# A change to a kernel

A Trainium2 kernel in raw Bass. Each change is traced through the code before it is run; then its result is given, and at the end why.

## The inputs

From the reference program:

~~~python
kernel_name = 'mk_macaron_d2_jaxref_r8_87f0fd'
~~~

The reference program's inputs, by name, type and shape:

~~~text
L0_attn_x: float32 [8, 256, 128]
L0_attn_ocr_context: float32 [4, 256, 128]
L0_attn_Wq: float32 [128, 128]
L0_attn_bq: float32 [128]
L0_attn_Wk: float32 [128, 128]
L0_attn_bk: float32 [128]
L0_attn_Wv: float32 [128, 128]
L0_attn_bv: float32 [128]
L0_attn_Wo: float32 [128, 128]
L0_attn_bo: float32 [128]
L0_attn_ocr_bias: float32 [128]
L0_ffn_Win: float32 [128, 64]
L0_ffn_bin_: float32 [64]
L0_ffn_W1: float32 [64, 16]
L0_ffn_b1: float32 [64, 16]
L0_ffn_W2: float32 [64, 16]
L0_ffn_b2: float32 [64]
L0_ffn_Wout: float32 [64, 128]
L0_ffn_bout: float32 [128]
L1_attn_W_dq: float32 [64, 128]
L1_attn_W_uq: float32 [128, 64]
L1_attn_W_dkv: float32 [64, 128]
L1_attn_W_uk: float32 [128, 64]
L1_attn_W_uv: float32 [128, 64]
L1_attn_W_o: float32 [128, 128]
L1_ffn_w_gate: float32 [352, 128]
L1_ffn_w_up: float32 [352, 128]
L1_ffn_w_down: float32 [128, 352]
~~~

## The kernel

This version passes the check below. Parts that the changes do not touch are left out, as marked.

~~~python
import numpy as np
import concourse.bass as bass
from concourse import mybir
from contextlib import ExitStack
B, S, D = 8, 256, 128
P = 128
H, HD = 16, 8
NT = B * S // P
M, INNER = 64, 16
KVL, QL = 64, 64
FI = 352
BLK = 16
NPART = 3
NQK = NPART * NPART * HD
NST = NQK + NPART
EPS = 1e-5
BAND = 2
# ... lines 18 to 24 stand in the diff
TIE_DOWN = 1.0 - 2.0 ** -22
PACKED = [("bin2", 1), ("w1", INNER), ("b1", INNER), ("w2", INNER), ("b2", 1), ("win", M), ("wout", D), ("bout", D),
          ("wqT", D), ("wkT", D), ("wvT", D), ("woT", D), ("bq", 1), ("ocr", 1), ("bk", 1), ("bv", D), ("bo", D),
          ("wuk", KVL), ("wuv", KVL), ("lwoT", D), ("wdn", FI)]
PACKED64 = [("wdq", D), ("wuqT", D), ("wdkv", D)]
PK_FFN = sum(w for _, w in PACKED[:8])
def build(nc, A, out_d):
    f32, bf16, i32 = mybir.dt.float32, mybir.dt.bfloat16, mybir.dt.int32
    ALU, ACT, AX = mybir.AluOpType, mybir.ActivationFunctionType, mybir.AxisListType
    ctx = ExitStack()
    sems = {}
    def sem(name):
        if name not in sems:
            sems[name] = ctx.enter_context(nc.semaphore(name))
        return sems[name]
    with ctx:
        def sb(name, shape, dt=f32):
            return ctx.enter_context(nc.sbuf_tensor(name, shape, dt))
        psum = ctx.enter_context(nc.psum_tensor("psum", [P, 8, 512], f32))
        bank = [psum[:, i] for i in range(8)]
        x = sb("x", [P, NT, D])
        ident = sb("ident", [P, P])
# ... lines 47 to 59 left out
            return tensor[:, lo:lo + dict(layout)[name]]
        bin2, w1, b1, w2, b2, win, wout, bout = (packed(pk, PACKED, k) for k in ("bin2", "w1", "b1", "w2", "b2", "win", "wout", "bout"))
        nb1 = sb("nb1", [P, INNER])
# ... lines 63 to 69 stand in the diff
        wdq, wuqT, wdkv = (packed(pk64, PACKED64, k) for k in ("wdq", "wuqT", "wdkv"))
        bqs = sb("bqs", [D, 1])
        wq1 = sb("wq1", [D, D])
        wq1T = sb("wq1T", [D, D])
        keffT = sb("keffT", [KVL, D])
        veff = sb("veff", [KVL, D])
        wk1 = sb("wk1", [D, D])
        wv1 = sb("wv1", [D, D])
        wgn = sb("wgn", [P, 3, D])
        wun = sb("wun", [P, 3, D])
        wgT = sb("wgT", [D, FI])
        wuT = sb("wuT", [D, FI])
        wdT = sb("wdT", [P, 3, D])
        def two(name, shape, dt=f32):
            return [sb(f"{name}{i}", shape, dt) for i in range(2)]
        stat = two("stat", [P, 4, 6])
        mv = two("mv", [P, 4, 2])
        carrier = sb("carrier", [P, 1])
        veps = two("veps", [P, 4])
        rstd = two("rstd", [P, 4])
        xn = two("xn", [P, 4, D])
        xT = two("xT", [D, 512])
# ... lines 92 to 97 stand in the diff
        q_dram = nc.dram_tensor("q_dram", (2, B, NPART, NPART, HD, H, S), bf16).ap()
        k_dram = nc.dram_tensor("k_dram", (2, B, NPART, HD, H, S), bf16).ap()
        v_all = sb("v_all", [P, NT, H, HD])
        v_b = two("v_b", [P, 2, H, 32])
        qst = [sb(f"qst{i}", [NST, HH, S], bf16) for i in range(4)]
        kst = [sb(f"kst{i}", [NST, HH, S], bf16) for i in range(4)]
        nm3 = two("nm3", [P, HH, 3])
        nm = two("nm", [P, HH, 2])
        nmr = sb("nmr", [P, HH * 2])
        nmb = sb("nmb", [P, NPART, HH * 2], bf16)
        nmp = two("nmp", [P, NPART, 32])
        nmT = two("nmT", [NPART * 32, P], bf16)
        pexp = [h_sb[0][:, 4 * i:4 * i + 4].rearrange("p (e a) c -> p e (a c)", e=2) for i in range(4)]
        ou = two("ou", [P, 2, 2, P])
        rsum = sb("rsum", [P, 2, HH, 1])
        o_sb = two("o_sb", [P, 2, H, HD])
        oT = sb("oT", [D, 2, P])
        def quant_buffers(tag, width):
            return {k: sb(f"{tag}_{k}", [P, width]) for k in "vptq"} | \
                   {k: sb(f"{tag}_{k}", [P, width // BLK]) for k in ("am", "sc", "rr", "rs")}
        hbuf = quant_buffers("hb", 2 * FI)
        xbuf = quant_buffers("xb", 2 * D)
        fx_q = two("fx_q", [P, 2 * D])
        fxT = two("fxT", [D, 2 * P])
        sg = sb("sg", [P, 2, FI])
        hh = sb("hh", [P, 2, FI])
        hq = two("hq", [P, 2, FI])
        hT = two("hT", [P, 3, 2 * P])
        block = ctx.enter_context(nc.Block())
        def wait(eng, name, value):
            if isinstance(value, int) and value <= 0:
                return
            eng.wait_ge(sem(name), value)
        def step(eng, which, ph, k):
            for name, v in ph["entry"].get((which, k), []):
                eng.wait_ge(sem(name), v)
            if which in ph:
                ph[which](eng, k + ph["first"], k % 2, lambda lag: 0 <= k - lag < ph["n"])
# ... lines 136 to 142 left out
        def ln_stats(dve, nu, par, lo, nt, ready):
            wait(dve, *ready)
            wait(dve, "ln_xn", nu)
            for t in range(nt):
                last = nc.vector.bn_stats(stat[par][:, t], x[:, bass.ds(lo + t, 1)].rearrange("p a d -> p (a d)"))
            last.then_inc(sem("ln_stat"), 1)
            dve.wait_ge(sem("ln_stat"), nu + 1)
            nc.vector.memset(carrier[:], 0.0)
            for t in range(nt):
                last = nc.vector.bn_aggr(mv[par][:, t], stat[par][:, t])
            last.then_inc(sem("ln_mv"), 1)
            dve.wait_ge(sem("ln_mv"), nu + 1)
            nc.vector.tensor_scalar(veps[par][:, 0:nt], mv[par][:, 0:nt, 1], EPS, None, ALU.add).then_inc(sem("ln_veps"), 1)
        def ln_norm(dve, nu, par, lo, nt, readers):
            dve.wait_ge(sem("ln_rstd"), nu + 1)
            for name, v in readers:
                wait(dve, name, v)
            for t in range(nt):
                last = nc.vector.tensor_scalar(xn[par][:, t], x[:, bass.ds(lo + t, 1)].rearrange("p a d -> p (a d)"),
                                               mv[par][:, t, 0:1], rstd[par][:, t:t + 1], ALU.subtract, ALU.mult)
            last.then_inc(sem("ln_xn"), 1)
        def ln_pool(pool, nu, par, nt):
            pool.wait_ge(sem("ln_veps"), nu + 1)
            nc.gpsimd.tensor_tensor(rstd[par][:, 0:nt], veps[par][:, 0:nt], mhalf[:, 0:nt], ALU.pow).then_inc(sem("ln_rstd"), 1)
        def xT_pe(pe, nu, tu, par):
            pe.wait_ge(sem("ln_xn"), nu + 1)
            wait(pe, "xT_copied", tu)
            for t in range(4):
                last = nc.tensor.transpose(bank[0][:, t * P:(t + 1) * P], xn[par][:, t], ident[:])
            last.then_inc(sem("xT_ps"), 1)
        def xT_act(act, tu, par, reader, count):
            act.wait_ge(sem("xT_ps"), tu + 1)
            wait(act, reader, count)
            nc.scalar.activation(xT[par][:], bank[0], ACT.Copy).then_inc(sem("xT_copied"), 1)
        def bias_pool(pool, lo, nt, bias, ready, value, done):
            pool.wait_ge(sem(ready), value)
# ... lines 179 to 185 stand in the diff
                nc.tensor.matmul(bank[1][0:M, 0:256], win[:], xT[par][:, 0:256], start=True, stop=True)
                nc.tensor.matmul(bank[1][M:P, 0:256], win[:], xT[par][:, 256:512], start=True, stop=True).then_inc(sem("f_sps"), 1)
            def pe_g(pe, u, par, js):
                if js[0] == 0:
                    wait(pe, "f_g", u - 1)
# ... lines 191 to 200 stand in the diff
                wait(pe, "f_x", u - 1)
                for t in range(4):
                    r = slice(M * (t // 2), M * (t // 2) + M)
                    last = nc.tensor.matmul(bank[4 + 2 * par + t // 2][:, (t % 2) * P:(t % 2) * P + P], g_sb[par][r, (t % 2) * P:(t % 2) * P + P],
                                            wout[r, :], start=True, stop=True)
                last.then_inc(sem("f_ops"), 1)
            def pe_body(pe, k, par, there):
# ... lines 208 to 218 stand in the diff
                    u = k
# ... lines 220 to 226 stand in the diff
                        nc.scalar.activation(h_sb[par][:, j], s_sb[par][:], ACT.Relu, bias=b1[:, j:j + 1], scale=w1[:, j:j + 1]).then_inc(sem("f_ha"), 1)
                if there(1):
# ... lines 229 to 256 stand in the diff
                if there(1) and k - 1 in quantise:
                    weight_pool(pool, quantise[k - 1])
                if there(0):
                    bias_pool(pool, 4 * (k - f0), 4, hbout, "ln_xn", k + (nu0 - f0) + 1, "f_xb")
            return dict(pe=pe_body, act=act_body, dve=dve_body, pool=pool_body, first=f0, n=4, entry=entry)
        NSAVE = 16 * 2 * (NPART + 1)
        def proj_phase(inst, nu0, tu0, x_ready, entry, prepare):
            p0, l0 = 4 * inst, inst == 0
            wq, wk, wv = (wqT, wkT, wvT) if l0 else (wq1, wk1, wv1)
            def pe_qkv(pe, u, par):
                pe.wait_ge(sem("xT_copied"), u + (tu0 - p0) + 1)
# ... lines 268 to 274 left out
                last.then_inc(sem("p_vps"), 1)
# ... lines 276 to 291 left out
            def act_second(act, u, par, which, tag):
                act.wait_ge(sem(f"p_{tag}r"), u + 1)
                nc.scalar.activation(parts[which][par][:, :, 1], qk_r[which][:], ACT.Copy).then_inc(sem(f"p_{tag}2"), 1)
            def split_first(eng, ops, u, par, which, tag):
                eng.wait_ge(sem(f"p_{tag}f"), u + 1)
                wait(eng, f"p_{tag}parts", u)
                ops.tensor_tensor(qk_r[which][:], qk_f[which][par][:], parts[which][par][:, :, 0], ALU.subtract).then_inc(sem(f"p_{tag}r"), 1)
            def split_second(eng, ops, u, par, which, tag):
                eng.wait_ge(sem(f"p_{tag}2"), u + 1)
                ops.tensor_tensor(parts[which][par][:, :, 2], qk_r[which][:], parts[which][par][:, :, 1], ALU.subtract).then_inc(sem(f"p_{tag}parts"), 1)
            def sp_save(sp, u, par):
                sp.wait_ge(sem("p_qparts"), u + 1)
                sp.wait_ge(sem("p_kparts"), u + 1)
                for e in range(2):
                    el = bass.ds(2 * (u - p0) + e, 1)
                    for j in range(NPART):
                        sp.dma_start(q_dram[inst, el, :, j].rearrange("a i d h t -> (a d h) i t"), parts[0][par][:, e]).then_inc(sem(f"p_dram{par}"), 16)
                    sp.dma_start(k_dram[inst, el].rearrange("a j d h t -> (a d h) j t"), parts[1][par][:, e]).then_inc(sem(f"p_dram{par}"), 16)
            def dve_v(dve, u, par):
                dve.wait_ge(sem("p_vps"), u + 1)
                for t in range(4):
                    dst = v_all[:, bass.ds(4 * (u - p0) + t, 1)].rearrange("p a h d -> p (a h) d")
# ... lines 314 to 319 left out
            def pe_body(pe, k, par, there):
                if there(1):
                    pe_qkv(pe, k - 1, 1 - par)
                if there(0):
                    xT_pe(pe, k + (nu0 - p0), k + (tu0 - p0), par)
                for n in prepare.get(k - p0, []):
                    pe_prepare(pe, n)
            def act_body(act, k, par, there):
                if there(1):
                    act_first(act, k - 1, 1 - par, 0, "q")
                    act_first(act, k - 1, 1 - par, 1, "k")
                if there(0):
                    xT_act(act, k + (tu0 - p0), par, "p_vps", k - 1)
                for n in prepare.get(k - p0, []):
                    act_prepared(act, n)
                if there(1):
                    act_second(act, k - 1, 1 - par, 0, "q")
                    act_second(act, k - 1, 1 - par, 1, "k")
# ... lines 338 to 363 left out
        def attn_phase(inst):
# ... lines 365 to 369 left out
            def sp_stack(sp, qd, slot):
                bpar = slot // 2
                el = bass.ds(2 * (qd - q0) + bpar, 1)
                wait(sp, "a_pv", PR * 4 * qd + PR * (slot - 3))
                hs = slice(heads(slot), heads(slot) + HH)
                sp.dma_start(qst[slot][0:NQK], q_dram[inst, el, :, :, :, hs].rearrange("a i j d h t -> (a i j d) h t")).then_inc(sem(f"a_stack{slot}"), 16)
                for i in range(NPART):
                    r = slice(i * NPART * HD, (i + 1) * NPART * HD)
                    sp.dma_start(kst[slot][r], k_dram[inst, el, :, :, hs].rearrange("a j d h t -> (a j d) h t")).then_inc(sem(f"a_stack{slot}"), 16)
# ... lines 379 to 381 left out
            def sp_rows(sp, qd, slot):
                sp.wait_ge(sem("a_nTc"), 4 * qd + (slot + 1))
                for i in range(NPART):
                    sp.dma_start(qst[slot][NQK + i:NQK + i + 1].rearrange("o h (t q) -> o h t q", q=P),
                                 nmT[slot % 2][32 * i:32 * i + 2 * HH, :]).then_inc(sem(f"a_row{slot}"), 16)
            def pe_scores(pe, qd, slot, p):
                if p == 0:
                    pe.wait_ge(sem(f"a_stack{slot}"), NSTACK * (qd + 1))
                for e in range(2):
                    h = 2 * p + e
                    wait(pe, "a_max", HH * 4 * qd + (HH * slot + h - 1))
# ... lines 393 to 442 left out
            def pe_ouT(pe, qd, slot):
                pe.wait_ge(sem("a_ou"), 4 * qd + (slot + 1))
                wait(pe, "a_o", 4 * qd + slot)
# ... lines 446 to 451 left out
            def pe_maxT(pe, qd, slot):
                pe.wait_ge(sem("a_nmp"), 4 * qd + (slot + 1))
                wait(pe, "a_nTc", 4 * qd + slot)
                wait(pe, "a_o", 4 * qd + (slot - 2))
                if l0 and slot % 2 == 0:
                    wait(pe, "a_y", 2 * qd + (slot // 2) - 1)
                nc.tensor.transpose(bank[3][0:NPART * 32, 0:P], nmp[slot % 2][:].rearrange("p i r -> p (i r)"), ident[:]).then_inc(sem("a_nT"), 1)
            def pe_oT(pe, qd, bpar):
                pe.wait_ge(sem("a_o"), 4 * qd + (2 * bpar + 2))
# ... lines 461 to 474 left out
            def act_maxT(act, qd, slot):
                act.wait_ge(sem("a_nT"), 4 * qd + (slot + 1))
                wait(act, f"a_row{(slot - 2) % 4}", NROW * (qd + (1 if slot >= 2 else 0)))
                nc.scalar.activation(nmT[slot % 2][:], bank[3][0:NPART * 32, 0:P], ACT.Copy).then_inc(sem("a_nTc"), 1)
            def act_ou(act, qd, slot):
                act.wait_ge(sem("a_pv"), PR * 4 * qd + PR * (slot + 1))
                wait(act, "a_ouT", 4 * qd + (slot - 1))
                nc.scalar.activation(ou[slot % 2][:].rearrange("p g t q -> p (g t q)"), bank[2], ACT.Copy).then_inc(sem("a_ou"), 1)
            def act_oT(act, qd, bpar):
                act.wait_ge(sem("a_oT"), 2 * qd + (bpar + 1))
                wait(act, "a_yps", 2 * qd + bpar)
                nc.scalar.activation(oT[:].rearrange("d t q -> d (t q)"), bank[3][:, 0:2 * P], ACT.Copy).then_inc(sem("a_oTc"), 1)
            def dve_max(dve, qd, slot, p):
                for e in range(2):
                    h = 2 * p + e
                    dve.wait_ge(sem("a_s"), HH * 4 * qd + (HH * slot + h + 1))
                    if l0:
                        nc.vector.tensor_reduce(nm[slot % 2][:, h], bank[e].rearrange("p (t k) -> p t k", t=2), AX.X, ALU.max,
                                                negate=True).then_inc(sem("a_max"), 1)
                    else:
                        nc.vector.tensor_reduce(nm3[slot % 2][:, h], bank[e][:, 0:3 * P].rearrange("p (t k) -> p t k", t=3), AX.X, ALU.max,
                                                negate=True).then_inc(sem("a_max"), 1)
            def dve_split(dve, qd, slot):
                u = 4 * qd + slot
                dve.wait_ge(sem("a_max"), HH * 4 * qd + HH * (slot + 1))
# ... lines 500 to 506 left out
                nc.vector.tensor_tensor(nmr[:], m, nmb[:, 0], ALU.subtract).then_inc(sem("a_n2"), 1)
# ... lines 508 to 510 left out
                nc.vector.tensor_tensor(nmb[:, 2], nmr[:], nmb[:, 1], ALU.subtract).then_inc(sem("a_n4"), 1)
                dve.wait_ge(sem("a_n4"), u + 1)
                wait(dve, "a_nT", u - 1)
                nc.vector.tensor_copy(nmp[slot % 2][:, :, 0:2 * HH], nmb[:]).then_inc(sem("a_nmp"), 1)
            def dve_norm(dve, qd, slot):
                u = 4 * qd + slot
                dve.wait_ge(sem("a_ouT"), 4 * qd + (slot + 1))
                wait(dve, "a_o", u)
# ... lines 519 to 526 left out
                nc.vector.tensor_tensor(o_sb[slot // 2][:, :, heads(slot):heads(slot) + HH], ps[:, :, :, 0:HD],
                                        rsum[:].to_broadcast([P, 2, HH, HD]), ALU.mult).then_inc(sem("a_o"), 1)
            def dve_y(dve, qd, bpar):
                dve.wait_ge(sem("a_yps"), 2 * qd + (bpar + 1))
                xs = tiles(4 * (qd - q0) + 2 * bpar, 2)
                nc.vector.tensor_tensor(xs, bank[3][:, 0:2 * P].rearrange("p (t d) -> p t d", t=2), xs, ALU.add).then_inc(sem("a_y"), 1)
            def pool_x(pool, qd, bpar):
                pool.wait_ge(sem("a_o"), 4 * qd + (2 * bpar + 2))
                xs = tiles(4 * (qd - q0) + 2 * bpar, 2)
                nc.gpsimd.tensor_tensor(xs, xs, o_sb[bpar][:].rearrange("p t h d -> p t (h d)"), ALU.add).then_inc(sem("a_x"), 1)
# ... lines 537 to 619 left out
            def quad(eng, which, n, beside):
# ... lines 621 to 623 left out
                elif n == 1:
# ... lines 625 to 631 left out
            def back(eng, which):
# ... lines 633 to 644 left out
                        act_oT(eng, q0 + 3, 1)
                    if which == "dve":
                        dve_y(eng, q0 + 3, 1)
# ... lines 648 to 654 stand in the diff
                return t.rearrange("p (b k) -> p b k", k=BLK)
            am, sc, rr, rs = (bf[k][:, 0:nb] for k in ("am", "sc", "rr", "rs"))
            v, p, t, q = (bf[k][:, 0:width] for k in "vptq")
            if n == 1:
                wait(dve, f"{tag}s", count - 1)
            if n > 0:
                dve.wait_ge(sem(f"{tag}{n - 1}"), count)
            if n == 0:
                ins = nc.vector.tensor_reduce(am, blocks(src), AX.X, ALU.max, apply_absolute_value=True)
            elif n == 1:
                ins = nc.vector.tensor_scalar(sc, am, 1.0 / 6.0, 1e-12, ALU.mult, ALU.max)
            elif n == 2:
                ins = nc.vector.reciprocal(rr, sc)
            elif n == 3:
                ins = nc.vector.tensor_scalar(rs, rr, TIE_DOWN, None, ALU.mult)
            elif n == 4:
                return
# ... lines 672 to 682 stand in the diff
            pool.wait_ge(sem(f"{tag}3"), count)
            nc.gpsimd.tensor_tensor(bf["v"][:, 0:width].rearrange("p (b k) -> p b k", k=BLK), src.rearrange("p (b k) -> p b k", k=BLK),
# ... lines 685 to 694 stand in the diff
            d0 = 8 * inst
            def pe_f(pe, u, par):
                pe.wait_ge(sem("xqs"), u + 1)
                wait(pe, "d_xT", u)
                for t in range(2):
                    last = nc.tensor.transpose(bank[0][:, t * P:(t + 1) * P], fx_q[par][:, t * D:(t + 1) * D], ident[:])
                last.then_inc(sem("d_xTps"), 1)
                pe.wait_ge(sem("d_xT"), u + 1)
                for t in range(2):
                    wait(pe, "d_sg", 2 * u + t - 1)
                    nc.tensor.matmul(bank[1 + t][:, 0:FI], fxT[par][:, t * P:(t + 1) * P], wgT[:], start=True, stop=True).then_inc(sem("d_gps"), 1)
                    wait(pe, "d_h", 2 * u + t - 1)
# ... lines 707 to 720 stand in the diff
                                                start=(c == 0), stop=(c == 2))
                last.then_inc(sem("d_ops"), 1)
            def act_f(act, u, par):
                act.wait_ge(sem("d_xTps"), u + 1)
                wait(act, "d_ups", 2 * u - 2)
                nc.scalar.activation(fxT[par][:], bank[0][:, 0:2 * P], ACT.Copy).then_inc(sem("d_xT"), 1)
                for t in range(2):
                    act.wait_ge(sem("d_gps"), 2 * u + (t + 1))
                    wait(act, "d_h", 2 * u + t - 1)
                    nc.scalar.activation(sg[:, t], bank[1 + t][:, 0:FI], ACT.Silu).then_inc(sem("d_sg"), 1)
            def act_o(act, u, par):
                act.wait_ge(sem("d_hTps"), u + 1)
                wait(act, "d_ops", u)
                nc.scalar.activation(hT[par][:, 0:2].rearrange("p c t -> p (c t)"), bank[5], ACT.Copy)
# ... lines 735 to 785 stand in the diff
            return t[:].rearrange("j (h d) -> j d h", d=HD)
        products = [(wq1, wdq, by_width(wuqT), 0),
                    (wq1T, wuqT[:], by_width(wdq), 0),
# ... lines 789 to 792 left out
        def pe_prepare(pe, n):
            if n >= len(products):
                return pe_transpose(pe, n)
            dst, lhsT, rhs, needs = products[n]
            wait(pe, "c_pc", max(needs, n - 1))
            nc.tensor.matmul(bank[6 + n % 2][0:dst.shape[0], 0:D], lhsT, rhs, start=True, stop=True).then_inc(sem("c_pe"), 1)
        def act_prepared(act, n):
# ... lines 800 to 802 left out
            dst = products[n][0]
            nc.scalar.activation(dst[:], bank[6 + n % 2][0:dst.shape[0], 0:D], ACT.Copy).then_inc(sem("c_pc"), 1)
        weights = ((wgn[:].rearrange("p c k -> p (c k)"), 3 * D), (wun[:].rearrange("p c k -> p (c k)"), 3 * D), (wdn[:], FI))
        def weight_step(dve, c, n):
            src, width = weights[c]
            if n == 0:
                dve.wait_ge(sem("in_w"), NLOAD)
            quant_step(dve, n, src, width, hbuf, "hq", c + 1)
        def weight_pool(pool, c):
            src, width = weights[c]
            quant_v_pool(pool, src, width, hbuf, "hq", c + 1)
            quant_pool(pool, src, width, hbuf, "hq", c + 1, [])
        def pe_transpose(pe, n):
# ... lines 816 to 819 left out
            for b in range(3):
                if c < 2:
                    last = nc.tensor.transpose(out[:, b * P:b * P + KB[b]], (wgn, wun)[c][0:KB[b], b], ident[0:KB[b], 0:KB[b]])
                else:
                    last = nc.tensor.transpose(out[0:KB[b], b * P:(b + 1) * P], wdn[:, b * P:b * P + KB[b]], ident[:])
            last.then_inc(sem("c_pe"), 1)
        def act_transposed(act, n):
            c = n - len(products)
            ps = bank[6 + n % 2]
            if c < 2:
                nc.scalar.activation((wgT, wuT)[c][:], ps[:, 0:FI], ACT.Copy).then_inc(sem("c_pc"), 1)
# ... lines 831 to 839 stand in the diff
                g.affine_select(out=mask_f2[:], in_=mask_f[:], compare_op=ALU.is_ge, fill=NEG, base=0,
                                pattern=[[1, P]], channel_multiplier=-1).then_inc(sem("c_m"), 1)
                eng.wait_ge(sem("c_m"), 2)
                g.affine_select(out=mask_f[:], in_=mask_f[:], compare_op=ALU.is_ge, fill=NEG, base=0,
                                pattern=[[-1, P]], channel_multiplier=1).then_inc(sem("c_m"), 1)
                eng.wait_ge(sem("c_b"), 1)
                g.affine_select(out=band_f[:], in_=band_f[:], compare_op=ALU.is_ge, fill=0.0, base=0,
                                pattern=[[1, P + 2 * BAND]], channel_multiplier=-1).then_inc(sem("c_b"), 1)
# ... lines 848 to 862 stand in the diff
            if which == "dve":
                eng.wait_ge(sem("c_b"), 3)
                eng.wait_ge(sem("c_m"), 3)
                nc.vector.tensor_copy(identb[:], ident[:])
# ... lines 867 to 870 left out
                nc.vector.tensor_tensor(bqs[:], bq[:], ocr[:], ALU.add).then_inc(sem("c_q"), 1)
                eng.wait_ge(sem("c_q"), 1)
                nc.vector.tensor_scalar(bqs[:], bqs[:], QSCALE, None, ALU.mult).then_inc(sem("c_q"), 1)
# ... lines 874 to 877 left out
        ffn_a = ffn_phase(0, 0, 0, lambda t: (f"in_x{t}", 16), {}, {1: 0, 2: 1, 3: 2})
        proj_a = proj_phase(0, 4, 4, lambda t: ("f_x", t + 1),
                            {("pe", 1): [("f_x", 3)],
                             ("pe", 2): [("f_x", 4)]},
                            {2: (0, 1, 2), 3: (3, 4, 5), 4: (6, 7, 8)})
        attn_a = attn_phase(0)
        ffn_b = ffn_phase(1, 8, 8, lambda t: ("a_y", 2 * (t + 1)),
# ... lines 885 to 897 stand in the diff
                    step(eng, which, ph, k)
            def both(ph, lo, hi, then):
                for k in range(lo, hi):
                    step(eng, which, ph, k)
                    step(eng, which, then, k - lo)
            def next_ffn(slot):
# ... lines 904 to 919 stand in the diff
            attn_a["prefetch"](eng, which)
            run(proj_a, 4, 6)
            attention(attn_a, next_ffn)
            if which in ("pe", "act"):
                step(eng, which, ffn_b, 0)
            run(ffn_b, 1, 4)
# ... lines 926 to 939 stand in the diff
            sp.dma_start(x[:, 0:4], xv[:, 0:4]).then_inc(sem("in_x0"), 16)
            sp.dma_start(pk[:, 0:PK_FFN], A["packed"][:, 0:PK_FFN]).then_inc(sem("in_f"), 16)
            for c in range(1, 4):
                sp.dma_start(x[:, 4 * c:4 * c + 4], xv[:, 4 * c:4 * c + 4]).then_inc(sem(f"in_x{c}"), 16)
            sp.dma_start(pk[:, PK_FFN:], A["packed"][:, PK_FFN:]).then_inc(sem("in_w"), 16)
            sp.dma_start(pk64[:], A["packed64"]).then_inc(sem("in_w"), 16)
            sp.wait_ge(sem("c_wz"), 2)
            for dst, name in ((wgn, "L1_ffn_w_gate"), (wun, "L1_ffn_w_up")):
                sp.dma_start(dst[:, 0:2], A[name][0:2 * P].rearrange("(c p) k -> p c k", p=P)).then_inc(sem("in_w"), 16)
                sp.dma_start(dst[0:FI - 2 * P, 2], A[name][2 * P:FI]).then_inc(sem("in_w"), 16)
            program(sp, "sp")
            ov = out_d.rearrange("b (t p) d -> p (b t) d", p=P)
            for c in range(4):
                sp.wait_ge(sem("d_x"), 8 + 2 * (c + 1))
                sp.dma_start(ov[:, 4 * c:4 * c + 4], x[:, 4 * c:4 * c + 4]).then_inc(sem("out"), 16)
            sp.wait_ge(sem("out"), 4 * 16)
        NLOAD = 16 * (2 + 4)
        @block.gpsimd
        def _(pool):
            g = nc.gpsimd
            g.memset(ident[:], 0.0).then_inc(sem("c_z"), 1)
            pool.wait_ge(sem("c_z"), 1)
            g.affine_select(out=ident[:], in_=ident[:], compare_op=ALU.not_equal, fill=1.0, base=0,
# ... lines 963 to 970 left out
        def _(dve):
            v = nc.vector
            dve.wait_ge(sem("c_id"), 1)
# ... lines 974 to 980 stand in the diff
            v.tensor_reduce(b2s[:], w2b1[:, HA:INNER], AX.X, ALU.add).then_inc(sem("c_v"), 1)
            dve.wait_ge(sem("c_v"), 2)
            v.tensor_tensor(b2e[:], b2[:], b2s[:], ALU.add).then_inc(sem("c_small"), 1)
# ... lines 984 to 994 left out
def pack(inputs):
    def two(a):
        return np.concatenate([a, a], axis=0)
# ... lines 998 to 1002 left out
    have = dict(
        bin2=two(g["L0_ffn_bin_"][:, None]), w1=two(g["L0_ffn_W1"]), b1=two(g["L0_ffn_b1"]), w2=two(g["L0_ffn_W2"]),
# ... lines 1005 to 1021 left out
    return run(nc, [arrays], core_ids=[0]).results[0]["out_x"]
~~~

## The check

Each version is built for the chip and then run in the instruction-level simulator with its race detector on. The run must end, and the outputs must be finite and agree with the reference within bounds. A version can fail by a data race, a semaphore race, a deadlock, NaN or inf, wrong values, a read of memory that it has not written, or a refusal by the build. The simulator fills memory that was never written with NaN and refuses most reads of bytes that still belong to an earlier tile.

## Change 1, to the kernel above

~~~diff
--- before.py
+++ after.py
@@ -18,7 +18,8 @@
 BAND_UNIT = 10.0
 QSCALE = BAND_UNIT / HD ** 0.5
 HH = H // 2
-HA = 6
+HA = 9
+HP = 11
 NEG = -1e30
 ROUND = 1.5 * 2.0 ** 22
 EXP_BITS = 0x7F800000
@@ -63,7 +64,7 @@
         w2b1 = sb("w2b1", [P, INNER])
         b2s = sb("b2s", [P, 1])
         b2e = sb("b2e", [P, 1])
-        dw2 = sb("dw2", [P, INNER, P])
+        dw2 = sb("dw2", [P, HP, P])
         hbout = sb("hbout", [P, D])
         wqT, wkT, wvT, woT, bq, ocr, bk, bv, bo = (packed(pk, PACKED, k) for k in ("wqT", "wkT", "wvT", "woT", "bq", "ocr", "bk", "bv", "bo"))
         wuk, wuv, lwoT, wdn = (packed(pk, PACKED, k) for k in ("wuk", "wuv", "lwoT", "wdn"))
@@ -92,6 +93,8 @@
         s_sb = two("s_sb", [P, 256])
         h_sb = two("h_sb", [P, INNER, 256])
         g_sb = two("g_sb", [P, 256])
+        hv = two("hv", [P, 256])
+        hsum = two("hsum", [P, 256])
         qk_f = [two("q_f", [D, 2, S]), two("k_f", [D, 2, S])]
         qk_r = [sb("q_r", [D, 2, S]), sb("k_r", [D, 2, S])]
         parts = [two("q_parts", [D, 2, NPART, S], bf16), two("k_parts", [D, 2, NPART, S], bf16)]
@@ -179,7 +182,6 @@
             nc.gpsimd.tensor_tensor(tiles(lo, nt), tiles(lo, nt), bias[:].unsqueeze(1).to_broadcast([P, nt, D]), ALU.add).then_inc(sem(done), 1)
         def ffn_phase(inst, nu0, tu0, x_ready, entry, quantise={}):
             f0 = 4 * inst
-            nd = INNER - HA
             def pe_s(pe, u, par):
                 pe.wait_ge(sem("xT_copied"), u + (tu0 - f0) + 1)
                 wait(pe, "f_s", u)
@@ -191,10 +193,13 @@
                 for j in js:
                     if j < HA:
                         pe.wait_ge(sem("f_ha"), u * HA + (j + 1))
+                    elif j < HP:
+                        pe.wait_ge(sem("f_hd"), u * (HP - HA) + (j - HA + 1))
                     else:
-                        pe.wait_ge(sem("f_hd"), u * nd + (j - HA + 1))
-                    last = nc.tensor.matmul(bank[2 + par][:, 0:256], dw2[:, j], h_sb[par][:, j], start=(j == 0), stop=(j == INNER - 1))
-                if js[-1] == INNER - 1:
+                        pe.wait_ge(sem("f_sum"), (u + 1) * (INNER - HP))
+                    last = nc.tensor.matmul(bank[2 + par][:, 0:256], dw2[:, j] if j < HP else ident[:],
+                                            h_sb[par][:, j] if j < HP else hsum[par][:], start=(j == 0), stop=(j == HP))
+                if js[-1] == HP:
                     last.then_inc(sem("f_gps"), 1)
             def pe_out(pe, u, par):
                 pe.wait_ge(sem("f_g"), u + 1)
@@ -208,11 +213,11 @@
                 if there(0):
                     xT_pe(pe, k + (nu0 - f0), k + (tu0 - f0), par)
                 if there(1):
-                    pe_g(pe, k - 1, 1 - par, range(0, INNER // 2))
+                    pe_g(pe, k - 1, 1 - par, range(0, HP // 2))
                 if there(0):
                     pe_s(pe, k, par)
                 if there(1):
-                    pe_g(pe, k - 1, 1 - par, range(INNER // 2, INNER))
+                    pe_g(pe, k - 1, 1 - par, range(HP // 2, HP + 1))
                     pe_out(pe, k - 1, 1 - par)
             def act_body(act, k, par, there):
                 if there(0):
@@ -220,7 +225,7 @@
                     xT_act(act, u + (tu0 - f0), par, "f_sps", u - 1)
                     act.wait_ge(sem("f_sps"), u + 1)
                     wait(act, "f_gps", u - 1)
-                    wait(act, "f_hd", (u - 1) * nd)
+                    wait(act, "f_hv", (u - 1) * (INNER - HP))
                     nc.scalar.activation(s_sb[par][:], bank[1][:, 0:256], ACT.Identity, bias=bin2[:, 0:1]).then_inc(sem("f_s"), 1)
                     act.wait_ge(sem("f_s"), u + 1)
                     for j in range(HA):
@@ -229,28 +234,43 @@
                     u = k - 1
                     act.wait_ge(sem("f_gps"), u + 1)
                     wait(act, "f_ops", u - 1)
-                    nc.scalar.activation(g_sb[1 - par][:], bank[3 - par][:, 0:256], ACT.Identity, bias=b2e[:, 0:1]).then_inc(sem("f_g"), 1)
+                    nc.scalar.activation(g_sb[1 - par][:], bank[3 - par][:, 0:256], ACT.Copy).then_inc(sem("f_g"), 1)
+            def dve_hidden(dve, u, par):
+                ns = INNER - HP
+                dve.wait_ge(sem("f_s"), u + 1)
+                wait(dve, "f_gps", u - 1)
+                def hidden(out, j):
+                    return nc.vector.tensor_scalar(out, s_sb[par][:], w1[:, j:j + 1], nb1[:, j:j + 1], ALU.mult, ALU.max)
+                for i in range(ns):
+                    j = HP + i
+                    wait(dve, "f_sum", u * ns + (i - 1))
+                    hidden(hv[i % 2][:], j).then_inc(sem("f_hv"), 1)
+                    if i < HP - HA:
+                        hidden(h_sb[par][:, HA + i], HA + i).then_inc(sem("f_hd"), 1)
+                    if u in quantise:
+                        for n in range(2 * i, min(2 * i + 2, STEPS)):
+                            weight_step(dve, quantise[u], n)
+                    dve.wait_ge(sem("f_hv"), u * ns + (i + 1))
+                    if i == 0:
+                        ins = nc.vector.tensor_scalar(hsum[par][:], hv[i % 2][:], w2[:, j:j + 1], b2e[:, 0:1], ALU.mult, ALU.add)
+                    else:
+                        dve.wait_ge(sem("f_sum"), u * ns + i)
+                        ins = nc.vector.scalar_tensor_tensor(hsum[par][:], hv[i % 2][:], w2[:, j:j + 1], hsum[par][:], ALU.mult, ALU.add)
+                    ins.then_inc(sem("f_sum"), 1)
             def dve_body(dve, k, par, there):
                 if there(0):
                     nu = k + (nu0 - f0)
                     ln_stats(dve, nu, par, 4 * (k - f0), 4, x_ready(k - f0))
-                if there(1):
-                    u = k - 1
-                    dve.wait_ge(sem("f_s"), u + 1)
-                    wait(dve, "f_gps", u - 1)
-                    for j in range(HA, INNER):
-                        nc.vector.tensor_scalar(h_sb[1 - par][:, j], s_sb[1 - par][:], w1[:, j:j + 1], nb1[:, j:j + 1],
-                                                ALU.mult, ALU.max).then_inc(sem("f_hd"), 1)
-                        if u in quantise and j - HA < STEPS:
-                            weight_step(dve, quantise[u], j - HA)
-                if there(0):
-                    ln_norm(dve, nu, par, 4 * (k - f0), 4, [("xT_ps", k + (tu0 - f0) - 1)])
                 if there(2):
                     u = k - 2
                     dve.wait_ge(sem("f_ops"), u + 1)
                     dve.wait_ge(sem("f_xb"), u + 1)
                     xs = tiles(4 * (u - f0), 4).rearrange("p (a t) d -> p a (t d)", a=2)
                     nc.vector.scalar_tensor_tensor(xs, psum[:, 4 + 2 * par:6 + 2 * par, 0:2 * P], 0.5, xs, ALU.mult, ALU.add).then_inc(sem("f_x"), 1)
+                if there(0):
+                    ln_norm(dve, nu, par, 4 * (k - f0), 4, [("xT_ps", k + (tu0 - f0) - 1)])
+                if there(1):
+                    dve_hidden(dve, k - 1, 1 - par)
             def pool_body(pool, k, par, there):
                 if there(0):
                     ln_pool(pool, k + (nu0 - f0), par, 4)
@@ -648,7 +668,7 @@
                 elif which == "pool":
                     pool_x(eng, q0 + 3, 1)
             return dict(prefetch=prefetch, front=front, quad=quad, back=back)
-        STEPS = 9
+        STEPS = 8
         def quant_step(dve, n, src, width, bf, tag, count):
             nb = width // BLK
             def blocks(t):
@@ -672,11 +692,9 @@
             elif n == 5:
                 ins = nc.vector.tensor_scalar(p.bitcast(i32), v.bitcast(i32), EXP_BITS, None, ALU.bitwise_and)
             elif n == 6:
-                ins = nc.vector.tensor_scalar(p, p, 1.0, None, ALU.max)
-            elif n == 7:
-                ins = nc.vector.scalar_tensor_tensor(t, p, ROUND, v, ALU.mult, ALU.add)
+                ins = nc.vector.tensor_scalar(p, p, 1.0, ROUND, ALU.max, ALU.mult)
             else:
-                ins = nc.vector.scalar_tensor_tensor(q, p, -ROUND, t, ALU.mult, ALU.add)
+                ins = nc.vector.tensor_tensor(t, p, v, ALU.add)
             ins.then_inc(sem(f"{tag}{n}"), 1)
         def quant_v_pool(pool, src, width, bf, tag, count):
             nb = width // BLK
@@ -685,10 +703,13 @@
                                     bf["rs"][:, 0:nb].unsqueeze(2).to_broadcast([P, nb, BLK]), ALU.mult).then_inc(sem(f"{tag}4"), 1)
         def quant_pool(pool, dst, width, bf, tag, count, readers):
             nb = width // BLK
+            p, t, q = (bf[k][:, 0:width] for k in "ptq")
+            pool.wait_ge(sem(f"{tag}7"), count)
+            nc.gpsimd.tensor_tensor(q, t, p, ALU.subtract).then_inc(sem(f"{tag}8"), 1)
             pool.wait_ge(sem(f"{tag}8"), count)
             for name, v in readers:
                 wait(pool, name, v)
-            nc.gpsimd.tensor_tensor(dst.rearrange("p (b k) -> p b k", k=BLK), bf["q"][:, 0:width].rearrange("p (b k) -> p b k", k=BLK),
+            nc.gpsimd.tensor_tensor(dst.rearrange("p (b k) -> p b k", k=BLK), q.rearrange("p (b k) -> p b k", k=BLK),
                                     bf["sc"][:, 0:nb].unsqueeze(2).to_broadcast([P, nb, BLK]), ALU.mult).then_inc(sem(f"{tag}s"), 1)
         KB = (P, P, FI - 2 * P)
         def fp4_phase(inst, nu0, x_ready, entry):
@@ -707,14 +728,12 @@
                     nc.tensor.matmul(bank[3 + t][:, 0:FI], fxT[par][:, t * P:(t + 1) * P], wuT[:], start=True, stop=True).then_inc(sem("d_ups"), 1)
             def pe_o(pe, u, par):
                 pe.wait_ge(sem("hqs"), u + NW + 1)
-                wait(pe, "d_hT", u)
                 for c in range(3):
                     for t in range(2):
                         out = bank[5 + c // 2][0:KB[c], (c % 2) * 2 * P + t * P:(c % 2) * 2 * P + (t + 1) * P]
                         last = nc.tensor.transpose(out, hq[par][:, t, c * P:c * P + KB[c]], ident[:])
                 last.then_inc(sem("d_hTps"), 1)
                 pe.wait_ge(sem("d_hT"), u + 1)
-                wait(pe, "d_x", u)
                 for t in range(2):
                     for c in range(3):
                         last = nc.tensor.matmul(bank[7][:, t * P:(t + 1) * P], hT[par][0:KB[c], c, t * P:(t + 1) * P], wdT[0:KB[c], c],
@@ -735,51 +754,56 @@
                 nc.scalar.activation(hT[par][0:KB[2], 2], bank[6][0:KB[2], 0:2 * P], ACT.Copy).then_inc(sem("d_hT"), 1)
             def dve_body(dve, k, par, there):
                 nu = k + (nu0 - d0)
-                if there(0):
-                    ln_stats(dve, nu, par, 2 * (k - d0), 2, x_ready(k - d0))
-                if there(2):
-                    u = k - 2
+                if there(3):
+                    u = k - 3
                     wait(dve, "hq4", u + NW)
                     for t in range(2):
                         dve.wait_ge(sem("d_sg"), 2 * u + (t + 1))
                         dve.wait_ge(sem("d_ups"), 2 * u + (t + 1))
                         nc.vector.tensor_tensor(hh[:, t], bank[3 + t][:, 0:FI], sg[:, t], ALU.mult).then_inc(sem("d_h"), 1)
-                if there(0):
-                    ln_norm(dve, nu, par, 2 * (k - d0), 2, [])
-                    dve.wait_ge(sem("ln_xn"), nu + 1)
-                if there(2):
-                    dve.wait_ge(sem("d_h"), 2 * (k - 2) + 2)
-                for n in range(STEPS):
-                    if there(2):
-                        quant_step(dve, n, hh[:].rearrange("p t n -> p (t n)"), 2 * FI, hbuf, "hq", k - 2 + NW + 1)
-                    if there(0):
-                        quant_step(dve, n, xn[par][:, 0:2].rearrange("p t d -> p (t d)"), 2 * D, xbuf, "xq", k + 1)
+                if there(1):
+                    ln_norm(dve, nu - 1, 1 - par, 2 * (k - d0) - 2, 2, [])
+                    dve.wait_ge(sem("ln_xn"), nu)
                 if there(3):
-                    u = k - 3
+                    dve.wait_ge(sem("d_h"), 2 * (k - 3) + 2)
+                def quantise(n):
+                    if there(3):
+                        quant_step(dve, n, hh[:].rearrange("p t n -> p (t n)"), 2 * FI, hbuf, "hq", k - 3 + NW + 1)
+                    if there(1):
+                        quant_step(dve, n, xn[1 - par][:, 0:2].rearrange("p t d -> p (t d)"), 2 * D, xbuf, "xq", k)
+                for n in range(STEPS // 2):
+                    quantise(n)
+                if there(0):
+                    ln_stats(dve, nu, par, 2 * (k - d0), 2, x_ready(k - d0))
+                for n in range(STEPS // 2, STEPS - 1):
+                    quantise(n)
+                if there(4):
+                    u = k - 4
                     dve.wait_ge(sem("d_ops"), u + 1)
                     nc.vector.scalar_tensor_tensor(tiles(2 * (u - d0), 2), bank[7][:, 0:2 * P].rearrange("p (t d) -> p t d", t=2), 0.5,
                                                    tiles(2 * (u - d0), 2), ALU.mult, ALU.add).then_inc(sem("d_x"), 1)
+                quantise(STEPS - 1)
             def pool_body(pool, k, par, there):
+                if there(3):
+                    quant_v_pool(pool, hh[:].rearrange("p t n -> p (t n)"), 2 * FI, hbuf, "hq", k - 3 + NW + 1)
+                if there(1):
+                    quant_v_pool(pool, xn[1 - par][:, 0:2].rearrange("p t d -> p (t d)"), 2 * D, xbuf, "xq", k)
                 if there(0):
                     ln_pool(pool, k + (nu0 - d0), par, 2)
+                if there(3):
+                    quant_pool(pool, hq[1 - par][:].rearrange("p t n -> p (t n)"), 2 * FI, hbuf, "hq", k - 3 + NW + 1, [])
+                if there(1):
+                    quant_pool(pool, fx_q[1 - par][:], 2 * D, xbuf, "xq", k, [("d_xTps", k - 2)])
+            def pe_body(pe, k, par, there):
                 if there(2):
-                    quant_v_pool(pool, hh[:].rearrange("p t n -> p (t n)"), 2 * FI, hbuf, "hq", k - 2 + NW + 1)
-                if there(0):
-                    quant_v_pool(pool, xn[par][:, 0:2].rearrange("p t d -> p (t d)"), 2 * D, xbuf, "xq", k + 1)
+                    pe_f(pe, k - 2, par)
+                if there(4):
+                    pe_o(pe, k - 4, par)
+            def act_body(act, k, par, there):
                 if there(2):
-                    quant_pool(pool, hq[par][:].rearrange("p t n -> p (t n)"), 2 * FI, hbuf, "hq", k - 2 + NW + 1, [("d_hTps", k - 3)])
-                if there(0):
-                    quant_pool(pool, fx_q[par][:], 2 * D, xbuf, "xq", k + 1, [("d_xTps", k - 1)])
-            def pe_body(pe, k, par, there):
-                if there(1):
-                    pe_f(pe, k - 1, 1 - par)
-                if there(3):
-                    pe_o(pe, k - 3, 1 - par)
-            def act_body(act, k, par, there):
-                if there(1):
-                    act_f(act, k - 1, 1 - par)
-                if there(3):
-                    act_o(act, k - 3, 1 - par)
+                    act_f(act, k - 2, par)
+                if there(4):
+                    act_o(act, k - 4, par)
             return dict(pe=pe_body, act=act_body, dve=dve_body, pool=pool_body, first=d0, n=8, entry=entry)
         NW = 3
         def by_width(t):
@@ -831,9 +855,11 @@
             else:
                 nc.scalar.activation(wdT[:, 0:2].rearrange("p c d -> p (c d)"), ps[:, 0:2 * D], ACT.Copy)
                 nc.scalar.activation(wdT[0:KB[2], 2], ps[0:KB[2], 2 * D:3 * D], ACT.Copy).then_inc(sem("c_pc"), 1)
-        def masks(eng, which):
-            g, v = nc.gpsimd, nc.vector
-            if which == "pool":
+        def constants(eng, which, stage):
+            g = nc.gpsimd
+            if which != "pool":
+                return
+            if stage == 0:
                 g.memset(mask_f[:], 0.0).then_inc(sem("c_m"), 1)
                 g.memset(band_f[:], 1.0).then_inc(sem("c_b"), 1)
                 eng.wait_ge(sem("c_m"), 1)
@@ -848,15 +874,15 @@
                 eng.wait_ge(sem("c_b"), 2)
                 g.affine_select(out=band_f[:], in_=band_f[:], compare_op=ALU.is_ge, fill=0.0, base=2 * BAND,
                                 pattern=[[-1, P + 2 * BAND]], channel_multiplier=1).then_inc(sem("c_b"), 1)
+            if stage == 1:
                 for i in range(2):
                     g.memset(v_b[i][:, :, :, HD:HD + 1], 1.0)
                     g.memset(v_b[i][:, :, :, HD + 1:], 0.0)
                     g.memset(nmp[i][:], 0.0)
-                for i in range(4):
+            if stage >= 1:
+                for i in (2 * stage - 2, 2 * stage - 1):
                     last = g.memset(kst[i][:], 1.0)
                 last.then_inc(sem("c_const"), 1)
-            if which == "sp":
-                eng.wait_ge(sem("c_const"), 1)
         def biases(eng, which):
             if which != "sp":
                 eng.wait_ge(sem("in_w"), NLOAD)
@@ -885,13 +911,13 @@
                           {("pe", 0): [("a_max", HH * 16)],
                            ("pe", 1): [("a_y", 8), ("c_pc", len(products) + 3), ("a_exp", PR * 16)]})
         fp4_a = fp4_phase(0, 12, lambda t: ("f_x", 5) if isinstance(t, int) and t < 2 else ("f_x", 8),
-                          {("pe", 1): [("f_x", 8)]})
+                          {("pe", 2): [("f_x", 8)]})
         proj_b = proj_phase(1, 20, 12, lambda t: ("d_x", 2 * (t + 1)),
                             {("pe", 1): [("d_sg", 16), ("d_h", 16)],
                              ("pe", 2): [("d_hT", 8), ("d_x", 8)]}, {})
         attn_b = attn_phase(1)
         fp4_b = fp4_phase(1, 24, lambda t: ("a_x", t + 1) if isinstance(t, int) and t < 2 else ("a_x", 8),
-                          {("pe", 1): [("a_max", HH * 32), ("a_o", 32)]})
+                          {("pe", 2): [("a_max", HH * 32), ("a_o", 32)]})
         def program(eng, which):
             def run(ph, lo, hi):
                 for k in range(lo, hi):
@@ -904,16 +930,19 @@
                 if slot == 3 and which in ("dve", "pool"):
                     step(eng, which, ffn_b, 0)
             def next_fp4(slot):
-                if slot == 3:
-                    step(eng, which, fp4_b, 0)
+                if slot >= 2:
+                    step(eng, which, fp4_b, slot - 2)
             def attention(at, beside):
                 at["front"](eng, which)
                 for n in (0, 1, 3):
                     at["quad"](eng, which, n, beside)
                 at["back"](eng, which)
-            run(ffn_a, 0, 1)
-            masks(eng, which)
-            run(ffn_a, 1, 4)
+            for k in range(4):
+                step(eng, which, ffn_a, k)
+                if k:
+                    constants(eng, which, k - 1)
+            if which == "sp":
+                eng.wait_ge(sem("c_const"), 2)
             biases(eng, which)
             both(ffn_a, 4, 6, proj_a)
             run(proj_a, 2, 4)
@@ -926,14 +955,13 @@
             both(ffn_b, 4, 6, fp4_a)
             run(fp4_a, 2, 4)
             loop(eng, which, fp4_a, 4, 8)
-            both(fp4_a, 8, 11, proj_b)
-            run(proj_b, 3, 4)
+            both(fp4_a, 8, 12, proj_b)
             attn_b["prefetch"](eng, which)
             run(proj_b, 4, 6)
             attention(attn_b, next_fp4)
-            run(fp4_b, 1, 4)
+            run(fp4_b, 2, 4)
             loop(eng, which, fp4_b, 4, 8)
-            run(fp4_b, 8, 11)
+            run(fp4_b, 8, 12)
         @block.sync
         def _(sp):
             xv = A["L0_attn_x"].rearrange("b (t p) d -> p (b t) d", p=P)
@@ -974,7 +1002,7 @@
             dve.wait_ge(sem("in_f"), 16)
             v.tensor_scalar(nb1[:], b1[:], -1.0, None, ALU.mult)
             v.tensor_scalar(hbout[:], bout[:], 0.5, None, ALU.mult).then_inc(sem("c_hb"), 1)
-            for j in range(INNER):
+            for j in range(HP):
                 last = v.tensor_scalar(dw2[:, j], ident[:], w2[:, j:j + 1], None, ALU.mult)
             v.tensor_tensor(w2b1[:], w2[:], b1[:], ALU.mult).then_inc(sem("c_v"), 1)
             dve.wait_ge(sem("c_v"), 1)
~~~

### Trace

1. The hunks in order.
- `HA` 6 to 9, new `HP` = 11.
- `dw2` shrinks to 11 columns; `hv` and `hsum` pairs are added.
- `nd` goes; `pe_g` runs j = 0..11, using `f_ha`, `f_hd`, `f_sum`, banks 2/3.
- ACT waits on `f_hv`; `g_sb` becomes a plain Copy. `dve_hidden` is new and runs last in the FFN DVE body.
- `STEPS` 9 to 8; `q = t - p` moves to Pool with `{tag}7` and `{tag}8`.
- `pe_o` loses its waits `d_hT >= u` and `d_x >= u`.
- fp4 deepens by one step: norm at k-1, `pe_f` at k-2, `hh` at k-3, `pe_o` and `d_x` at k-4. `hq` loses its `d_hTps` reader wait.
- Masks split into three stages, `c_const` reaches 2.
- fp4 PE entries move from 1 to 2; proj_b's entry dict is context, unchanged.
- The program uses `both(fp4_a, 8, 12, proj_b)`, `next_fp4` on slots 2 and 3, and fp4_b runs to 12.

2. FFN algebra. Terms 0..8 come from ACT, 9 and 10 through `dw2`, 11..15 through `hsum`. `b2s` sums `w2b1[:, HA:INNER]`, j = 9..15, exactly the terms using `max(w1*s, -b1)`. `b2e` enters once, at i == 0. The matmul with `ident` adds `hsum` at j = 11, the stop index. Values agree.

3. Is `hv` overwritten while being read? For i = 2, u = 0, the wait is `f_sum >= 1`, the read of i = 0. For u = 1, i = 0, the wait is `f_sum >= 4`, yet the previous reader of `hv[0]` is i = 4, count 5. DVE at k = 2 first waits `f_ops >= 1` for `f_x`; that follows `f_g`, `f_gps`, and PE's `f_sum >= 5`. For u = 3 the same chain gives 15. Ordered.

4. `s_sb[par]` for u = 2: ACT waits `f_hv >= 5`, the last `hv` of unit 0. The `f_hd` reads were issued earlier on DVE, whose queue is strict FIFO by the Trainium skill's PSUM page, and waits on `f_sum` lie between them and the last `hv`. `hsum` and `h_sb` rewrites wait `f_gps >= u - 1`. Closed.

5. Can the FFN order stall? At k = 2 DVE's `f_x` needs `f_ops` of unit 0, from PE step 1, which needs `f_sum` 5 from DVE step 1 and `f_g` from ACT step 1. At k = 5, unit 3 is served by DVE step 4. No cycle.

6. Quantisation. The DVE FFN loop gives steps 0-1, 2-3, 4-5, 6-7 and then an empty range. Step 4 returns after waiting on 3; step 5 waits for Pool's `v`. Step 7 writes `t`; Pool waits 7, writes `q`, waits 8, multiplies. `p` is a power of two times ROUND, so the subtraction uses the same product as before. The next rewrite of `p` follows step 1's wait on `{tag}s`. All operands are SBUF fp32, allowed on Pool.

7. Removed `wait(pe, "d_x", u)`: who protects bank 7? `pe_o(u)` waits `hqs`, which follows `hq7` of unit u, issued at DVE step u+3 after `d_x` of unit u-1. That orders it. The removed `d_hT` wait was already met by the `d_hT >= u` wait inside `pe_o(u-1)`. `hq` reuse is covered likewise: step 7 follows DVE's `d_ops` wait, which follows the transposes.

8. Constants: stages 1 and 2 each increment `c_const` once, for `kst` 0-1 and 2-3; SP waits for 2. `nmp` and `v_b` are written in stage 1. The SBUF change is -2560 + 4096 = +1536 bytes per partition; the total cannot be formed.

9. Hand-over from fp4_a to proj_b. `both` steps `ph` at k, then `then` at k - 8:
- k = 8: PE `pe_f(6)`, `pe_o(4)`, then proj_b step 0.
- k = 9: `pe_f(7)`, `pe_o(5)`, then proj_b step 1.
- k = 10: `pe_o(6)`, then proj_b step 2.
- k = 11: `pe_o(7)`, then proj_b step 3.
The entry dict holds `("pe", 2): [("d_hT", 8), ("d_x", 8)]`, and `step` performs those waits before the body. Is 8 reachable by PE at proj_b step 2?

10. `d_hT` is incremented once per unit, on the last activation of `act_o`, which first waits `d_hTps >= u + 1`. `d_hTps` is incremented only after `pe_o`'s transposes. At k = 10 PE has issued `pe_o(0)` to `pe_o(6)`: at most 7 increments, so `d_hT` stops at 7. The eighth needs `pe_o(7)`, which stands at k = 11 behind this very wait on the PE queue. Before the change `pe_o` ran at k-3, so unit 7 was issued at k = 10 ahead of the wait, and 8 was reachable.

11. Could the count come higher from another source? fp4_b's units run only later, after proj_b, and the dynamic loop over 4..8 covers units 0..3 of `pe_o` once each. k = 8..11 covers 4..7. The total is exactly 8. `d_x >= 8` depends on the same `pe_o(7)`, and stands at 7 as well.

12. The step 1 entry is worth a check: `("d_h", 16)` at PE k = 9. Unit 7's `hh` product is now at DVE k = 10, behind proj_b step 1 on DVE. If that DVE step waits for `pe_qkv` of unit 0, which PE issues after its own entry wait, the cycle closes one step sooner. The DVE body of proj is left out, so this stays possible only; step 10 needs no unseen line.

13. fp4_b has no following phase; its steps 0 and 1 on slots 2 and 3 issue no PE work, and the pe 2 entry asks for `a_max` 256 and `a_o` 32, attention totals. No hazard there.

14. Weighing: no printed access is unordered or unwritten ahead of the hand-over. PE is certain on every schedule to stop at the latest on `d_hT >= 8`, with the only producer behind it in its own queue, and the other engines then starve. The forecast is a deadlock at the fp4_a to proj_b transition.

Verdict before the run: it deadlocks (chance of passing: 3 in 100).

### Result

The version failed with a data race.

~~~text
PsumBankConflict: PSUM bank conflict (core 0): Activation READ(psum) and the earlier PE WRITE(psum) both use PSUM bank 0, partitions 0-31, and nothing orders them: the earlier instruction is PE instruction #1731 and engine Activation is only synchronized with PE instructions through #1729.
Prior Instruction I-6941 :  PE Matmult out=[dt.float32@psum_set+128:[[4096, 128], [1, 128]]] in=[dt.float32@ident_set:[[128, 128], [1, 128]], dt.float32@fx_q1_set+128:[[256, 128], [1, 128]]] start_tensor_calc=True stop_tensor_calc=True is_transpose=True tile_size=(128, 128) tile_position=(0, 0)  update:S[d_xTps]++1
Current Instruction I-4354 : ACT Activation wait:S[p_vps]>=3 out=[dt.float32@xT0_set:[[512, 128], [1, 512]]] in=[dt.float32@psum_set:[[4096, 128], [1, 512]], 0, 1, 0] func=ActivationFunctionType.Copy  update:S[xT_copied]++1
~~~

## Trying a fix

The Activation with `p_vps` >= 3 is `xT_act` at proj_b step 0 (k = 4); it reads bank 0. PE #1731 is the second transpose of `pe_f(7)`: `fx_q1`, columns from 128, `d_xTps`. With `both(fp4_a, 8, 12, proj_b)`, PE issues proj_b's `xT_pe` at k = 8 and `pe_f(7)` at k = 9. `pe_f(7)` waits only for `xqs` >= 8 and `d_xT` >= 7, neither following that copy, so it overwrites unread transposes. Formerly `pe_f(7)` preceded step 0. Delaying `pe_f` to k-2 set this off. The hand-over must keep `pe_f(7)` before `xT_pe`. A wait on `xT_copied` would leave the trace's deadlock: `d_hT` and `d_x` stop at 7 at most. Starting proj_b one step later mends both. `next_fp4` steps issue no PE work.

~~~diff
--- before.py
+++ after.py
@@ -956,5 +956,7 @@
             run(fp4_a, 2, 4)
             loop(eng, which, fp4_a, 4, 8)
-            both(fp4_a, 8, 12, proj_b)
+            run(fp4_a, 8, 9)
+            both(fp4_a, 9, 12, proj_b)
+            run(proj_b, 3, 4)
             attn_b["prefetch"](eng, which)
             run(proj_b, 4, 6)
~~~

PE now issues `pe_f(7)` and its `d_xT` >= 8 wait before `xT_pe`, and `pe_o(7)` before proj_b step 2, so both entry counts of 8 are reachable. DVE computes `hh` of unit 7 before proj_b step 1, so `d_h` reaches 16. This restores the old relative order at the seam and keeps the deeper pipeline. The remaining risk lies later: fp4_b beside attention at slots 2 and 3, partly in left-out lines, has not yet been reached. Chance of passing: 84 in 100.

The patched version passed the check.

The pass confirms that the race at the hand-over is gone, though the patched version was not run on a chip. The patch cures the fault, since `pe_f(7)` now waits for its own copy before `xT_pe` writes. It gives up the overlap of fp4_a step 8 with proj_b step 0 and keeps the deeper pipeline. The deadlock was never reported by a run; that the same lines remove it rests on the recount and on this pass.

## Why change 1 failed

The rule is that of the Trainium skill's PSUM page: two engines that touch one bank and quadrant need an order between them. Before the change, unit 7's own second `d_xT` wait in `pe_f` drained `bank[0]` before proj_b's first transposes. A chip is exposed too: a `PSUM_COLLISION`, or ACT copying overwritten columns.

The trace in hindsight. Step 9 lists the order correctly but stops short. It wrote "k = 9: `pe_f(7)`, `pe_o(5)`, then proj_b step 1" below "then proj_b step 0", but asked only about semaphore counts, not about the `bank[0]` that both phases share. Step 14's "no printed access is unordered or unwritten ahead of the hand-over" speaks only of the code before the overlap, so it passes over this race inside it, and its forecast of a deadlock as the failure is wrong.

The deadlock of steps 9 to 11 recounts correctly, but the failing run stopped at the earlier race and never reached it. The patched version does not have it, since proj_b step 2 moves to k = 11, behind `pe_o(7)`. Step 12's possible cycle is also moved away: proj_b step 1 now pairs with k = 10, after unit 7's `hh`.

To carry over. When a pipeline gains a stage and overlaps the next phase, list every PSUM bank that both phases use. Wherever a queue turns from one phase to the other, in either direction, find what orders the next access to that bank after the accesses that other engines still owe it. After a first fault is found, still check earlier trips of the same overlap.
